# Hand-synchronised five-engine pipeline for a grouped 1-D convolution with residual, followed by a per-sample conditioned channel mix

A Trainium2 kernel in raw Bass, reviewed for correctness before it was run.

## The reference

~~~python
import numpy as np
import jax
import jax.numpy as jnp
def _softmax(x, axis=-1):
    return jax.nn.softmax(x, axis=axis)
def _gelu(x):
    return jax.nn.gelu(x, approximate=True)
def _silu(x):
    return jax.nn.silu(x)
def _sigmoid(x):
    return jax.nn.sigmoid(x)
def _layernorm(x, axis=-1, eps=1e-05):
    m = jnp.mean(x, axis=axis, keepdims=True)
    v = jnp.var(x, axis=axis, keepdims=True)
    return (x - m) / jnp.sqrt(v + eps)
def _scatter_add(tgt, idx, src, axis=0):
    return tgt.at[idx].add(src)
def _segment_sum(src, seg, n):
    return jax.ops.segment_sum(src, seg, n)
kernel_name = 'mk_cond_resid_d2_seqx_r4_3ade89'
def setup_inputs(seed: int=0):
    np.random.seed(seed)
    _w = jnp.asarray
    def _rec_inputs():
        import jax
        import jax.numpy as jnp
        _rk = jax.random.key(seed)
        x = -0.000125 + 0.9999 * jax.random.normal(jax.random.fold_in(_rk, 1), (128, 64, 1024), jnp.float32)
        _lenS = 64 - jax.random.randint(jax.random.fold_in(_rk, 7), (128,), 0, max(1, 64 // 4) + 1, jnp.int32)
        _lenS2 = 64 - jax.random.randint(jax.random.fold_in(_rk, 8), (128,), 0, max(1, 64 // 4) + 1, jnp.int32)
        cond_128 = 0.0061147 + 1.02565 * jax.random.normal(jax.random.fold_in(_rk, 11), (128, 128), jnp.float32)
        fside_S_0 = -0.022604 + 0.987366 * jax.random.normal(jax.random.fold_in(_rk, 12), (64,), jnp.float32)
        return (x, cond_128, fside_S_0)
    x, cond_128, fside_S_0 = _rec_inputs()
    def _L0_cond_setup():
        import jax, jax.numpy as jnp
        import numpy as np
        from jax import lax
        N, C_IN, L = (32, 64, 1024)
        C_OUT, K, GROUPS = (64, 9, 4)
        C_DIM, PAD, STRIDE = (128, 4, 1)
        key = jax.random.key(seed)
        k1, k2, k3, k4, k5 = jax.random.split(key, 5)
        x = jax.random.normal(k1, (N, C_IN, L), dtype=jnp.float32)
        c = jax.random.normal(k2, (N, C_DIM), dtype=jnp.float32)
        weight = jax.random.normal(k3, (C_OUT, C_IN // GROUPS, K), dtype=jnp.float32)
        c_weight = jax.random.normal(k4, (C_OUT, C_DIM), dtype=jnp.float32)
        bias = jax.random.normal(k5, (C_OUT,), dtype=jnp.float32)
        return {'x': x, 'c': c, 'weight': weight, 'c_weight': c_weight, 'bias': bias}
    _L0_cond_all = _L0_cond_setup()
    _L0_cond_in = {k: v for k, v in _L0_cond_all.items() if k in ('weight', 'c_weight')}
    del _L0_cond_all
    def _L1_cond_setup():
        import jax, jax.numpy as jnp
        import numpy as np
        K = 8
        T = 1.0
        D_EMBD = 128
        IN_C = 64
        OUT_C = 64
        BS = 32
        H = 1024
        HID = 128
        key = jax.random.key(seed)
        ks = jax.random.split(key, 10)
        s = lambda fan_in: 1.0 / np.sqrt(fan_in)
        return {'x': jax.random.normal(ks[0], (BS, IN_C, H), dtype=jnp.float32), 'embedding': jax.random.normal(ks[1], (BS, D_EMBD), dtype=jnp.float32), 'W0': jax.random.normal(ks[2], (D_EMBD, HID), dtype=jnp.float32) * s(D_EMBD), 'b0': jnp.zeros((HID,), dtype=jnp.float32), 'W1': jax.random.normal(ks[3], (HID, HID), dtype=jnp.float32) * s(HID), 'b1': jnp.zeros((HID,), dtype=jnp.float32), 'W2': jax.random.normal(ks[4], (HID, K), dtype=jnp.float32) * s(HID), 'b2': jnp.zeros((K,), dtype=jnp.float32), 'weight': jax.random.normal(ks[5], (K, OUT_C, IN_C, 1), dtype=jnp.float32) * s(IN_C), 'bias_k': jax.random.normal(ks[6], (K, OUT_C), dtype=jnp.float32) * 0.1}
    _L1_cond_all = _L1_cond_setup()
    _L1_cond_in = {k: v for k, v in _L1_cond_all.items() if k in ('W0', 'b0', 'W1', 'b1', 'W2', 'b2', 'weight', 'bias_k')}
    del _L1_cond_all
    return {'x': x, 'cond_128': cond_128, 'fside_S_0': fside_S_0, 'L0_cond_weight': _L0_cond_in['weight'], 'L0_cond_c_weight': _L0_cond_in['c_weight'], 'L1_cond_W0': _L1_cond_in['W0'], 'L1_cond_b0': _L1_cond_in['b0'], 'L1_cond_W1': _L1_cond_in['W1'], 'L1_cond_b1': _L1_cond_in['b1'], 'L1_cond_W2': _L1_cond_in['W2'], 'L1_cond_b2': _L1_cond_in['b2'], 'L1_cond_weight': _L1_cond_in['weight'], 'L1_cond_bias_k': _L1_cond_in['bias_k']}
def reference(x, cond_128, fside_S_0, L0_cond_weight, L0_cond_c_weight, L1_cond_W0, L1_cond_b0, L1_cond_W1, L1_cond_b1, L1_cond_W2, L1_cond_b2, L1_cond_weight, L1_cond_bias_k):
    import jax
    import jax.numpy as jnp
    def _L0_cond_ref(x, c, weight, c_weight, bias):
        import jax, jax.numpy as jnp
        import numpy as np
        from jax import lax
        N, C_IN, L = (32, 64, 1024)
        C_OUT, K, GROUPS = (64, 9, 4)
        C_DIM, PAD, STRIDE = (128, 4, 1)
        out = lax.conv_general_dilated(x, weight, window_strides=(STRIDE,), padding=[(PAD, PAD)], dimension_numbers=('NCH', 'OIH', 'NCH'), feature_group_count=GROUPS)
        ctx = jnp.einsum('nd,od->no', c, c_weight)
        out = out + ctx[:, :, None] + bias[None, :, None]
        return out
    def _L1_cond_ref(x, embedding, W0, b0, W1, b1, W2, b2, weight, bias_k):
        import jax, jax.numpy as jnp
        import numpy as np
        K = 8
        T = 1.0
        D_EMBD = 128
        IN_C = 64
        OUT_C = 64
        BS = 32
        H = 1024
        HID = 128
        h = jax.nn.gelu(embedding @ W0 + b0, approximate=False)
        h = jax.nn.gelu(h @ W1 + b1, approximate=False)
        att = jax.nn.softmax((h @ W2 + b2) / T, axis=-1)
        agg_w = jnp.einsum('bk,koi->boi', att, weight[..., 0])
        agg_b = att @ bias_k
        out = jnp.einsum('boi,bih->boh', agg_w, x) + agg_b[:, :, None]
        return out
    x = x + _L0_cond_ref(x, cond_128, L0_cond_weight, L0_cond_c_weight, fside_S_0)
    x = x + _L1_cond_ref(x, cond_128, L1_cond_W0, L1_cond_b0, L1_cond_W1, L1_cond_b1, L1_cond_W2, L1_cond_b2, L1_cond_weight, L1_cond_bias_k)
    return x
_drawn_inputs = setup_inputs
def setup_inputs(seed=0):
    import zlib
    import numpy as np
    out = dict(_drawn_inputs(seed))
    spreads = {'L1_cond_b0': (0.0, 0.607), 'L1_cond_b1': (0.0, 0.431), 'L1_cond_b2': (0.0, 0.337)}
    factors = {'L1_cond_bias_k': 28.039}
    for name, (base, spread) in spreads.items():
        noise = np.random.default_rng([zlib.crc32(name.encode()), seed]).standard_normal(out[name].shape)
        drawn = base * np.exp(spread * noise) if base else spread * noise
        out[name] = jnp.asarray(drawn.astype(out[name].dtype))
    for name, factor in factors.items():
        out[name] = (out[name] * factor).astype(out[name].dtype)
    return out
~~~

## The kernel

A first version; none has passed the check yet.

The kernel fuses both residual layers over 32 blocks of four samples. It moves x into a phase-by-channel layout with 32×32 vector transposes, and runs the 9-tap grouped convolution as split hi/lo float32r matmuls with the residual folded into the weights. It transposes back and applies a per-sample 64×64 mix matrix (attention-weighted experts plus identity), with all biases folded into one column per pair. Raw semaphores pipeline loads, transposes, splits, matmuls, evacuation and stores, so several blocks are in flight at once.

~~~python
from contextlib import ExitStack
import numpy as np
import concourse.bass as bass
from concourse import mybir
F32 = mybir.dt.float32
F32R = mybir.dt.float32r
I32 = mybir.dt.int32
ALU = mybir.AluOpType
ACT = mybir.ActivationFunctionType
AX = mybir.AxisListType
P = 128
NS, C, L = 128, 64, 1024
G, TAPS, PAD = 4, 9, 4
CG = C // G
KQ = 4
PH = 8
NJ = L // PH
JB = NJ // 32
CC = CG // KQ
SG = 2 * G
S = 4
NB = NS // S
PR = S // 2
NP = NS // 2
KE = 8
D = 128
XW = PAD + PR * L
TJ = NJ + 1
BANK = 512
def build(nc, x, cond_t, cw_t, fside, conv_w, w0, b0, w1, b1, w2, b2, mix_w, bias_k, consts, out):
    ctx = ExitStack()
    with ctx:
        def sb(name, shape, dt=F32):
            return ctx.enter_context(nc.sbuf_tensor(name, shape, dt))
        def ps(name, shape):
            return ctx.enter_context(nc.psum_tensor(name, shape, F32))
        def sem(name):
            return ctx.enter_context(nc.semaphore(name))
        xin = [sb(f"xin{i}", [P, XW]) for i in range(2)]
        xcol = sb("xcol", [P, PR * JB, PH, CC * SG])
        xph = [sb(f"xph{i}", [P, S, G, TJ]) for i in range(2)]
        xhi = [sb(f"xhi{i}", [P, S, G, TJ], F32R) for i in range(2)]
        xlo = [sb(f"xlo{i}", [P, S, G, TJ], F32R) for i in range(2)]
        ycol = sb("ycol", [P, PR * JB, PH * CC, 2, G])
        yz = sb("yz", [P, 4, PR, L])
        ynat = [yz[:, i] for i in range(2)]
        zout = [yz[:, 2 + i] for i in range(2)]
        mixw = yz[0:KE].rearrange("e a r l -> e (a r l)").rearrange("e (o p) -> e o p", p=P)
        mixt = sb("mixt", [P, CG, G, NS])
        mixv = [sb(f"mixv{i}", [P, PR, P]) for i in range(2)]
        wraw = sb("wraw", [P, 2, G, P])
        whi = sb("whi", [P, 2, G, P], F32R)
        wlo = sb("wlo", [P, 2, G, P], F32R)
        CW = 2 * P + P + C + 2 + SG
        cst = sb("cst", [P, CW])
        condt = sb("condt", [P, NS])
        cwt = sb("cwt", [P, P])
        w0s, w1s, w2s = sb("w0s", [P, D]), sb("w1s", [P, D]), sb("w2s", [P, KE])
        cols = sb("cols", [P, 3])
        b2s = sb("b2s", [1, KE])
        bks = sb("bks", [KE, P])
        ones = sb("ones", [1, P])
        zero = sb("zero", [P, PR, SG])
        h1, h2 = sb("h1", [P, NS]), sb("h2", [P, NS])
        negmax, esum, erec = sb("negmax", [P, 1]), sb("esum", [P, 1]), sb("erec", [P, 1])
        expv, att, attt = sb("expv", [P, KE]), sb("att", [P, KE]), sb("attt", [KE, NS])
        full = sb("full", [P, 2, NS])
        half = sb("half", [P, 2, NP])
        beta = sb("beta", [P, 2, NP])
        gam = [sb(f"gam{i}", [P, PR]) for i in range(2)]
        at = 0
        residual = cst[:, at:at + 2 * P].rearrange("p (b c) -> p b c", b=2); at += 2 * P
        ident = cst[:, at:at + P]; at += P
        same = cst[:, at:at + C]; at += C
        smask = cst[:, at:at + 2]; at += 2
        early = cst[:, at:at + SG].bitcast(I32)
        yps = [ps(f"yps{g}", [P, 2, PR * NJ]) for g in range(G)]
        zps = ps("zps", [P, L])
        gps = ps("gps", [P, BANK])
        sps = ps("sps", [P, BANK])
        x_in = [sem(f"x_in{i}") for i in range(2)]
        z_out = [sem(f"z_out{i}") for i in range(2)]
        p_in, pm_in, pw_in = sem("p_in"), sem("pm_in"), sem("pw_in")
        wrapped = sem("wrapped")
        cols_made = sem("cols_made")
        turned = sem("turned")
        edged = sem("edged")
        hi_made = sem("hi_made")
        lo_made = sem("lo_made")
        conv_done = sem("conv_done")
        ycol_made = sem("ycol_made")
        ynat_made = sem("ynat_made")
        mixv_made = sem("mixv_made")
        gam_mm = sem("gam_mm")
        gam_made = sem("gam_made")
        mix_done = sem("mix_done")
        z_made = sem("z_made")
        zeroed = sem("zeroed")
        w_sum, w_hi, w_lo = sem("w_sum"), sem("w_hi"), sem("w_lo")
        mm, gelu, sm, b_act, b_dve, agg_mm, agg_out = (sem(n) for n in (
            "mm", "gelu", "sm", "b_act", "b_dve", "agg_mm", "agg_out"))
        def x_rows(t, pair):
            return t.rearrange("(n s) (g c) l -> n c (s g) l", s=2, g=G)[bass.ds(pair, 1)].rearrange(
                "n c q l -> (n c) q l")
        block = ctx.enter_context(nc.Block())
        @block.sync
        def _(sp):
            def load(n, slot):
                if not (isinstance(n, int) and n < 2):
                    sp.wait_ge(cols_made, n - 1)
                for r in range(PR):
                    sp.dma_start(xin[slot][:, PAD + r * L:PAD + r * L + L], x_rows(x, 2 * n + r)).then_inc(x_in[slot], 16)
            def store(n, slot):
                for r in range(PR):
                    sp.wait_ge(z_made, 2 * n + r + 1)
                    sp.dma_start(x_rows(out, 2 * n + r), zout[slot][:, r]).then_inc(z_out[slot], 16)
            sp.dma_start(wraw[:], conv_w).then_inc(pw_in, 16)
            sp.dma_start(cst[:], consts).then_inc(pw_in, 16)
            load(0, 0)
            load(1, 1)
            load(2, 0)
            load(3, 1)
            with sp.Fori(0, NB // 2 - 2) as i:
                for c in range(2):
                    store(2 * i + c, c)
                    load(2 * i + c + 4, c)
            for n in range(NB - 4, NB):
                store(n, n % 2)
            for slot in range(2):
                sp.wait_ge(z_out[slot], 32 * (NB // 2))
        @block.gpsimd
        def _(pool):
            nc.gpsimd.memset(zero[:], 0.0).then_inc(zeroed, 1)
            for i in range(2):
                nc.gpsimd.memset(xph[i][:, :, :, NJ:TJ], 0.0).then_inc(zeroed, 1)
            nc.gpsimd.memset(ones[:], 1.0).then_inc(zeroed, 1)
            pool.wait_ge(w_hi, 1)
            nc.gpsimd.tensor_tensor(wlo[:], wraw[:], whi[:].bitcast(F32), ALU.subtract).then_inc(w_lo, 1)
            def low(n, slot):
                for h in range(2):
                    pool.wait_ge(hi_made, 2 * n + h + 1)
                    g = slice(2 * h, 2 * h + 2)
                    nc.gpsimd.tensor_tensor(xlo[slot][:, :, g], xph[slot][:, :, g], xhi[slot][:, :, g].bitcast(F32),
                                            ALU.subtract).then_inc(lo_made, 1)
            def matrices(n, slot):
                if not (isinstance(n, int) and n < 2):
                    pool.wait_ge(mix_done, 2 * n - 2)
                for r in range(PR):
                    nc.gpsimd.tensor_tensor(
                        mixv[slot][:, r].rearrange("p (c s g) -> p c s g", c=CG, s=2),
                        mixt[:, :, :, bass.ds(4 * n + 2 * r, 2)].rearrange("p c g s -> p c s g"),
                        smask.unsqueeze(1).unsqueeze(3).broadcast_to([P, CG, 2, G]),
                        ALU.mult).then_inc(mixv_made, 1)
            low(0, 0)
            low(1, 1)
            pool.wait_ge(agg_out, C // 4)
            matrices(0, 0)
            low(2, 0)
            matrices(1, 1)
            low(3, 1)
            matrices(2, 0)
            low(4, 0)
            with pool.Fori(1, NB // 2 - 2) as i:
                for c in range(2):
                    matrices(2 * i + c + 1, 1 - c)
                    low(2 * i + c + 3, 1 - c)
            matrices(NB - 3, 1)
            low(NB - 1, 1)
            matrices(NB - 2, 0)
            matrices(NB - 1, 1)
        @block.scalar
        def _(act):
            for k, (dst, src) in enumerate((
                    (condt, cond_t), (w0s, w0), (w1s, w1), (w2s, w2), (cwt, cw_t))):
                act.dma_start(dst[:], src).then_inc(p_in, 16)
            for k, src in enumerate((b0, b1, fside)):
                act.dma_start(cols[:, k:k + 1], src).then_inc(p_in, 16)
            act.dma_start(b2s[:], b2).then_inc(p_in, 16)
            act.dma_start(bks[:], bias_k).then_inc(pm_in, 16)
            act.dma_start(mixw, mix_w).then_inc(pm_in, 16)
            def wrap(n, slot):
                act.wait_ge(x_in[slot], 32 * (n // 2 + 1) if isinstance(n, int) else 16 * n + 32 - 16 * slot)
                nc.scalar.activation(xin[slot][:, 0:PAD], xin[slot][:, PR * L:], ACT.Copy).then_inc(wrapped, 1)
            def high(n, slot):
                act.wait_ge(edged, 3 * n + 3)
                for h in range(2):
                    if not (isinstance(n, int) and n < 2):
                        act.wait_ge(conv_done, 4 * n - 6 + 2 * h)
                    g = slice(2 * h, 2 * h + 2)
                    nc.scalar.activation(xhi[slot][:, :, g], xph[slot][:, :, g], ACT.Copy).then_inc(hi_made, 1)
            def evacuate(n, slot):
                for r in range(PR):
                    act.wait_ge(gam_mm, 2 * n + r + 1)
                    nc.scalar.activation(gam[slot][:, r:r + 1], gps[:, 2 * slot + r:2 * slot + r + 1], ACT.Identity,
                                         bias=beta[:, 1, bass.ds(2 * n + r, 1)]).then_inc(gam_made, 1)
                    act.wait_ge(gam_made, 2 * n + r + 1)
                    act.wait_ge(mix_done, 2 * n + r + 1)
                    if r == 0 and not (isinstance(n, int) and n < 2):
                        act.wait_ge(z_out[slot], 32 * (n // 2) if isinstance(n, int) else 16 * n - 16 * slot)
                    nc.scalar.activation(
                        zout[slot][:, r].rearrange("p (b j q) -> p b q j", b=JB, q=PH),
                        zps[:].rearrange("p (b q j) -> p b q j", b=JB, q=PH), ACT.Identity,
                        bias=gam[slot][:, r:r + 1]).then_inc(z_made, 1)
            def around(n, slot):
                wrap(n + 4, slot)
                evacuate(n, slot)
                high(n + 3, 1 - slot)
            act.wait_ge(w_sum, 1)
            nc.scalar.activation(whi[:], wraw[:], ACT.Copy).then_inc(w_hi, 1)
            wrap(0, 0)
            wrap(1, 1)
            act.wait_ge(p_in, 16 * 9)
            act.wait_ge(mm, 1)
            nc.scalar.activation(h1[:], sps[:, 0:NS], ACT.Gelu, bias=cols[:, 0:1]).then_inc(gelu, 1)
            act.wait_ge(mm, 2)
            nc.scalar.activation(h2[:], sps[:, NS:2 * NS], ACT.Gelu, bias=cols[:, 1:2]).then_inc(gelu, 1)
            act.wait_ge(sm, 1)
            nc.scalar.activation(expv[:], sps[:, 2 * NS:2 * NS + KE], ACT.Exp, bias=negmax[:],
                                 accum_out=esum[:]).then_inc(gelu, 1)
            act.wait_ge(mm, 4)
            nc.scalar.activation(attt[:], sps[0:KE, 3 * NS:4 * NS], ACT.Copy).then_inc(gelu, 1)
            nc.scalar.activation(full[:, 0], gps[:, 0:NS], ACT.Identity, bias=cols[:, 2:3]).then_inc(b_act, 1)
            act.wait_ge(mm, 5)
            nc.scalar.activation(full[:, 1], gps[:, NS:2 * NS], ACT.Copy).then_inc(b_act, 1)
            high(0, 0)
            high(1, 1)
            wrap(2, 0)
            high(2, 0)
            wrap(3, 1)
            act.wait_ge(b_dve, 4)
            for n in range(2):
                around(n, n)
            with act.Fori(1, NB // 2 - 2) as i:
                for c in range(2):
                    around(2 * i + c, c)
            evacuate(NB - 4, 0)
            high(NB - 1, 1)
            for n in range(NB - 3, NB):
                evacuate(n, n % 2)
        @block.vector
        def _(dve):
            def columns(n, slot):
                dve.wait_ge(wrapped, n + 1)
                if not (isinstance(n, int) and n < 1):
                    dve.wait_ge(turned, 2 * n)
                nc.vector.transpose(
                    xcol[:].rearrange("q b p c -> q (b p c)"),
                    xin[slot][:, 0:PR * L].rearrange("q (b j p) -> q b p j", j=32, p=PH)).then_inc(cols_made, 1)
            def phases(n, slot, r):
                if r == 0:
                    dve.wait_ge(cols_made, n + 1)
                    if isinstance(n, int) and n < 2:
                        dve.wait_ge(zeroed, 4)
                    else:
                        dve.wait_ge(lo_made, 2 * n - 2)
                nc.vector.transpose(
                    xph[slot][:, 2 * r:2 * r + 2, :, 0:NJ].rearrange("q s g (b j) -> q b (s g) j", j=32),
                    xcol[:, JB * r:JB * r + JB].rearrange("q b p (c h) -> q b h (p c)", c=CC)).then_inc(turned, 1)
            def edges(n, slot):
                dve.wait_ge(pw_in, 32)
                dve.wait_ge(turned, 2 * n + 2)
                v = xph[slot][:].rearrange("q (r s) g j -> q r (s g) j", r=PR)
                for r in range(PR):
                    nc.vector.copy_predicated(v[:, r, :, NJ], early, v[:, (r + 1) % PR, :, 0]).then_inc(edged, 1)
                dve.wait_ge(zeroed, 4)
                dve.wait_ge(edged, 3 * n + 2)
                nc.vector.copy_predicated(v[:, :, :, 0], early.unsqueeze(1).broadcast_to([P, PR, SG]),
                                          zero[:]).then_inc(edged, 1)
            def y_columns(n, g):
                dve.wait_ge(conv_done, 4 * n + g + 1)
                if g == 0 and not (isinstance(n, int) and n < 1):
                    dve.wait_ge(ynat_made, n)
                nc.vector.transpose(ycol[:, :, :, :, g].rearrange("q b c s -> q s b c"),
                                    yps[g][:].rearrange("q s (b j) -> q s b j", j=32)).then_inc(ycol_made, 1)
            def y_natural(n, slot):
                dve.wait_ge(ycol_made, 4 * n + 4)
                if not (isinstance(n, int) and n < 2):
                    dve.wait_ge(mix_done, 2 * n - 2)
                nc.vector.transpose(ynat[slot].rearrange("q r c -> q (r c)"),
                                    ycol[:].rearrange("q b c s g -> q (b c s g)")).then_inc(ynat_made, 1)
            def ahead(n, slot):
                columns(n, slot)
                phases(n, slot, 0)
                phases(n, slot, 1)
                edges(n, slot)
            dve.wait_ge(pw_in, 32)
            nc.vector.tensor_tensor(wraw[:], wraw[:], residual.unsqueeze(2).broadcast_to([P, 2, G, P]),
                                    ALU.add).then_inc(w_sum, 1)
            ahead(0, 0)
            dve.wait_ge(mm, 3)
            nc.vector.tensor_reduce(negmax[:], sps[:, 2 * NS:2 * NS + KE], AX.X, ALU.max, negate=True).then_inc(sm, 1)
            dve.wait_ge(gelu, 3)
            nc.vector.reciprocal(erec[:], esum[:]).then_inc(sm, 1)
            dve.wait_ge(sm, 2)
            nc.vector.tensor_scalar(att[:], expv[:], erec[:], None, ALU.mult).then_inc(sm, 1)
            dve.wait_ge(b_act, 2)
            for k in range(2):
                nc.vector.tensor_scalar(half[:, k], full[:, k, 0::2], smask[:, 0:1], None, ALU.mult).then_inc(b_dve, 1)
            for k in range(2):
                dve.wait_ge(b_dve, 1 + k)
                nc.vector.scalar_tensor_tensor(out=beta[:, k], in0=full[:, k, 1::2], scalar=smask[:, 1:2],
                                               in1=half[:, k], op0=ALU.mult, op1=ALU.add).then_inc(b_dve, 1)
            for a in range(C // 4):
                dve.wait_ge(agg_mm, a + 1)
                nc.vector.tensor_tensor(
                    mixt[:].rearrange("p c g b -> p (c g) b")[:, 4 * a:4 * a + 4],
                    yps[a % G][:].rearrange("p s (o b) -> p (s o) b", b=NS),
                    same[:, 4 * a:4 * a + 4].unsqueeze(2).broadcast_to([P, 4, NS]), ALU.add).then_inc(agg_out, 1)
            ahead(1, 1)
            ahead(2, 0)
            def step(n, slot, more=True):
                y_columns(n, 0)
                if more:
                    columns(n + 3, 1 - slot)
                y_columns(n, 1)
                if more:
                    phases(n + 3, 1 - slot, 0)
                y_columns(n, 2)
                if more:
                    phases(n + 3, 1 - slot, 1)
                y_columns(n, 3)
                if more:
                    edges(n + 3, 1 - slot)
                y_natural(n, slot)
            for n in range(2):
                step(n, n)
            with dve.Fori(1, NB // 2 - 2) as i:
                for c in range(2):
                    step(2 * i + c, c)
            step(NB - 4, 0)
            for n in range(NB - 3, NB):
                step(n, n % 2, more=False)
        @block.tensor
        def _(pe):
            pe.wait_ge(p_in, 16 * 9)
            nc.tensor.matmul(sps[:, 0:NS], w0s[:], condt[:], start=True, stop=True).then_inc(mm, 1)
            nc.tensor.matmul(gps[:, 0:NS], cwt[:], condt[:], start=True, stop=True)
            pe.wait_ge(gelu, 1)
            nc.tensor.matmul(sps[:, NS:2 * NS], w1s[:], h1[:], start=True, stop=True).then_inc(mm, 1)
            pe.wait_ge(gelu, 2)
            pe.wait_ge(zeroed, 4)
            nc.tensor.matmul(sps[:, 2 * NS:2 * NS + KE], h2[:], w2s[:], start=True, stop=False)
            nc.tensor.matmul(sps[:, 2 * NS:2 * NS + KE], ones[:], b2s[:], start=False, stop=True).then_inc(mm, 1)
            pe.wait_ge(sm, 3)
            pe.wait_ge(pw_in, 32)
            nc.tensor.matmul(sps[0:KE, 3 * NS:4 * NS], att[:], ident, start=True, stop=True).then_inc(mm, 1)
            pe.wait_ge(gelu, 4)
            pe.wait_ge(pm_in, 32)
            pe.wait_ge(b_act, 1)
            nc.tensor.matmul(gps[:, NS:2 * NS], bks[:], attt[:], start=True, stop=True).then_inc(mm, 1)
            for a in range(C // 4):
                if a >= G:
                    pe.wait_ge(agg_out, a - G + 1)
                for o in range(4):
                    last = nc.tensor.matmul(
                        yps[a % G][:, o // 2, o % 2 * NS:o % 2 * NS + NS], mixw[:, 4 * a + o], attt[:],
                        start=True, stop=True)
                last.then_inc(agg_mm, 1)
            pe.wait_ge(w_lo, 1)
            pe.wait_ge(agg_out, C // 4)
            def conv(n, slot, g):
                if g % 2 == 0:
                    pe.wait_ge(lo_made, 2 * n + g // 2 + 1)
                if not (isinstance(n, int) and n < 1):
                    pe.wait_ge(ycol_made, 4 * n - 3 + g)
                parts = [(wlo, xhi), (whi, xlo), (whi, xhi)]
                for i, (w, v) in enumerate(parts):
                    for b in range(2):
                        last = nc.tensor.matmul(yps[g][:].rearrange("p s (r j) -> p s r j", r=PR), w[:, b, g],
                                                v[slot][:, :, g, b:b + NJ].rearrange("p (r s) j -> p s r j", r=PR),
                                                start=i + b == 0, stop=i == 2 and b == 1)
                last.then_inc(conv_done, 1)
            def mix(n, slot, r):
                if r == 0:
                    pe.wait_ge(ynat_made, n + 1)
                pe.wait_ge(mixv_made, 2 * n + r + 1)
                if isinstance(n, int) and n + r < 1:
                    pe.wait_ge(b_act, 2)
                else:
                    pe.wait_ge(gam_made, 2 * n + r)
                nc.tensor.matmul(gps[:, 2 * slot + r:2 * slot + r + 1], mixv[slot][:, r], beta[:, 0, bass.ds(2 * n + r, 1)],
                                 start=True, stop=True).then_inc(gam_mm, 1)
                if not (isinstance(n, int) and n < 1 and r == 0):
                    pe.wait_ge(z_made, 2 * n + r)
                for h in range(2):
                    cut = slice(BANK * h, BANK * h + BANK)
                    last = nc.tensor.matmul(zps[:, cut], mixv[slot][:, r], ynat[slot][:, r, cut], start=True, stop=True)
                last.then_inc(mix_done, 1)
            def both(n, slot):
                conv(n, slot, 0)
                mix(n - 1, 1 - slot, 0)
                conv(n, slot, 1)
                conv(n, slot, 2)
                mix(n - 1, 1 - slot, 1)
                conv(n, slot, 3)
            for g in range(G):
                conv(0, 0, g)
            pe.wait_ge(b_dve, 4)
            both(1, 1)
            both(2, 0)
            with pe.Fori(1, NB // 2 - 1) as i:
                both(2 * i + 1, 1)
                both(2 * i + 2, 0)
            both(NB - 1, 1)
            mix(NB - 1, 1, 0)
            mix(NB - 1, 1, 1)
def constants():
    k, r = np.arange(P) // 32, np.arange(P) % 32
    phase, cc = r // CC, r % CC
    alike = (k[:, None] == k) & (cc[:, None] == cc)
    gap = phase[:, None] - phase
    residual = [alike & (gap == TAPS // 2), alike & (gap + PH == TAPS // 2)]
    c, s, g = np.arange(P) // SG, np.arange(P) // G % 2, np.arange(P) % G
    o = np.arange(C)
    same = (c[:, None] == o // G) & (g[:, None] == o % G)
    smask = s[:, None] == np.arange(2)
    early = np.repeat((phase < PAD)[:, None], SG, 1)
    return np.concatenate([*residual, np.eye(P) > 0, same, smask, early], 1).astype(np.float32)
def rows(v):
    v = v.reshape(-1, G, CG).transpose(0, 2, 1)[:, :, None, :]
    return np.broadcast_to(v, (v.shape[0], CG, 2, G)).reshape(-1, P)
def conv_places(w):
    w = w.reshape(G, KQ, CC, KQ, CC, TAPS).transpose(3, 4, 0, 1, 2, 5)
    at = np.zeros((KQ, PH, CC, 2, G, KQ, PH, CC), w.dtype)
    for b in range(2):
        for p in range(PH):
            for q in range(PH):
                if 0 <= p - q + PH * b < TAPS:
                    at[:, p, :, b, :, :, q, :] = w[..., p - q + PH * b]
    return at.reshape(P, 2, G, P)
def kernel(**inputs):
    import concourse.bacc as bacc
    from concourse.bass_utils import run_bass_kernel_spmd
    a = {n: np.asarray(v) for n, v in inputs.items()}
    mix_w = a["L1_cond_weight"].reshape(KE, G, CG, C).transpose(0, 2, 1, 3).reshape(KE * C, C)
    arrays = {
        "x": a["x"], "cond_t": a["cond_128"].T, "cw_t": rows(a["L0_cond_c_weight"].T),
        "fside": rows(a["fside_S_0"]).T, "conv_w": conv_places(a["L0_cond_weight"]),
        "w0": a["L1_cond_W0"], "b0": a["L1_cond_b0"][:, None], "w1": a["L1_cond_W1"], "b1": a["L1_cond_b1"][:, None],
        "w2": a["L1_cond_W2"], "b2": a["L1_cond_b2"][None], "mix_w": rows(mix_w).reshape(KE, C, P),
        "bias_k": rows(a["L1_cond_bias_k"]), "consts": constants(),
    }
    arrays = {f"in_{n}": np.ascontiguousarray(v) for n, v in arrays.items()}
    nc = bacc.Bacc("TRN2", target_bir_lowering=False, num_devices=1)
    args = [nc.dram_tensor(n, v.shape, mybir.dt.from_np(v.dtype), kind="ExternalInput").ap() for n, v in arrays.items()]
    args.append(nc.dram_tensor("out", (NS, C, L), F32, kind="ExternalOutput").ap())
    build(nc, *args)
    r = run_bass_kernel_spmd(nc, [arrays], core_ids=[0])
    return r.results[0]["out"]
~~~

## The check

The check is the build for the chip, then a run in the instruction-level simulator with its race detector on. The run must end, and the outputs must be finite and agree with the reference within bounds. The ways it can end:

A. it passes
B. a data race: two accesses to the same memory (SBUF, PSUM or DRAM) that nothing orders, a PSUM bank conflict among them
C. a semaphore race: a wait that different increments can meet, or an increment or clear that is not ordered with a wait and can change what the wait sees
D. deadlock or hang: instructions wait on each other for ever, whether the build finds the cycle, the simulator stops, or the run times out
E. NaN or inf turns up in an output or on the way
F. wrong values: finite, but they differ from the reference by more than the check allows
G. a read of memory that was never written or still holds another tile's data, or an access out of bounds
H. the build refuses the kernel: no space, an operand or instruction that the hardware rules do not allow, or a check of the builder such as low-precision accumulation
I. the chip stops the program with an error

## The review, before the run

**Layout and arithmetic.**
- `columns` then `phases` put x on partition (k, phase, cc). This agrees with `conv_places`, whose tap is `p - q + PH * b`.
- The wrap of four elements and the three `copy_predicated` calls give each pair its own tail in column `NJ` and zeros at the head.
- `y_columns` and `y_natural` return to (c, s, g) with free order (r, jb, q, j). The `zout` rearrange undoes that order.
- `mixv` is block-diagonal over s through `smask`, and `same` supplies the residual. `gam` = M·beta0 + beta1 is right.

**Space.** SBUF comes to about 170 KB per partition. PSUM is 4 + 2 + 1 + 1 = 8 banks.

**PSUM ordering.**
- `yps[g]`: conv waits `ycol_made >= 4n-3+g`, which is exactly `y_columns(n-1, g)`.
- `zps`: PE waits `z_made >= 2n+r`.
- `gps`: PE waits `gam_made >= 2n+r`, so ACT has left the bank.
- `sps` in setup alternates through `mm`, `gelu` and `sm`.
- Start flags: only `i + b == 0` starts a conv group, and each group has its own bank.

**SBUF reuse.**
- `xin`: load n waits `cols_made >= n-1`.
- `xcol`: `columns` waits `turned >= 2n`.
- `xph`: `phases` waits `lo_made >= 2n-2`.
- `xhi` and `xlo`: `high` waits `conv_done >= 4n-6+2h`; `low` follows through `hi_made`.
- `mixv` and `ynat` wait `mix_done >= 2n-2`; `zout` waits `z_out`.
- `mixw` aliases `yz`, but DVE has seen `agg_mm` reach 16 before the first `ynat` write.

**Semaphores.** `p_in` gets nine DMAs against `16 * 9`; `pw_in` and `pm_in` get two each. Compute semaphores each have one incrementing engine. A later load cannot satisfy an earlier `x_in` wait, because it is issued only after `columns` of that slot.

**Trip counts.** Taking the end as exclusive, every engine covers blocks 0..31 once: loads 4..31, `wrap` 4..31, `high` 3..31, `low` 5..31.

**Progress: the place that deserves the least trust.** ACT and SP are in-order streams, so the order of waits within each matters.

SP issues `load(0, 0)` to `load(3, 1)`, then enters `Fori(0, NB // 2 - 2)`. Its first trip does `store(2 * i + c, c)` before `load(2 * i + c + 4, c)`. So `load(4, 0)` sits behind `store(0, 0)`, which blocks on `sp.wait_ge(z_made, 2 * n + r + 1)`, that is `z_made >= 1` and then `>= 2`.

`z_made` is incremented only in ACT's `evacuate`. The first call is inside `around(0, 0)`, whose body is `wrap(n + 4, slot)`, then `evacuate(n, slot)`, then `high(n + 3, 1 - slot)`. So ACT first runs `wrap(4, 0)`, which waits `x_in[0] >= 32 * (4 // 2 + 1) = 96`.

Each load adds two DMAs of 16, so 32. Slot 0 has received blocks 0 and 2 only, which makes 64. The remaining 32 come from `load(4, 0)`.

The cycle is:
- SP waits for `z_made >= 1` before `load(4, 0)`.
- ACT waits for `load(4, 0)` before `evacuate(0, 0)`.

No other engine loads `xin` or increments `z_made`, so nothing breaks it. Four blocks are preloaded, yet ACT needs the fifth before it retires the first. Wrapping after `evacuate`, or issuing the load before the store, would remove the cycle.

Everything before this point does progress. The setup chain completes, `ahead(0..2)` and `step(0)` have their `wrapped` counts (four by then), `conv(0)` finishes, and `mix(0)` r=0 can fill `zps`. ACT never comes to evacuate it.

**Before the stall.** The build could object to unequal shapes of equal size: `x_rows` gives [16, 8, 1024] against a [128, 1024] tile, and `columns` transposes a 4-D input into a flat output. No unordered access shows in the setup; same-engine dependences are guarded by `cols_made`, `turned`, `edged`, `b_dve` and `sm`. The hi/lo split leaves numerics sound, but no output gets that far.

Chances: A 3%, B 3%, C 1%, D 82%, E 1%, F 1%, G 1%, H 7%, I 1%.

Forecast: D

## The result

The version deadlocked.

~~~text
DeadlockException: Deadlock detected!
simulate(): machine quiescent with 37 timeline(s) still parked — deadlock:
  core 0 I-1014: parked on DeviceAcquire { device: Engine { engine: PE, component: WAIT_STAGE }, role: OTHER, parts: DeviceParts { mask: 65535, mode: 0 } }
  core 0 I-1014: parked on SemWait { wait: SyncWait { sync_type: semaphore, id: 118, ant_name: Some("gam_made"), wait_mode: sem_ge_imm, wait_value: Some(1), wait_reg: None }, receive_overhead_ns: 29 }
  core 0 I-1016: parked on DeviceAcquire { device: Engine { engine: PE, component: WAIT_STAGE }, role: OTHER, parts: DeviceParts { mask: 65535, mode: 0 } }
  core 0 I-1017: parked on DeviceAcquire { device: Engine { engine: PE, component: WAIT_STAGE }, role: OTHER, parts: DeviceParts { mask: 65535, mode: 0 } }
  core 0 I-1019: parked on DeviceAcquire { device: Engine { engine: PE, component: WAIT_STAGE }, role: OTHER, parts: DeviceParts { mask: 65535, mode: 0 } }
  core 0 I-1020: parked on DeviceAcquire { device: Engine { engine: PE, component: WAIT_STAGE }, role: OTHER, parts: DeviceParts { mask: 65535, mode: 0 } }
  core 0 I-1021: parked on DeviceAcquire { device: Engine { engine: PE, component: WAIT_STAGE }, role: OTHER, parts: DeviceParts { mask: 65535, mode: 0 } }
  core 0 I-1022: parked on DeviceAcquire { device: Engine { engine: PE, component: WAIT_STAGE }, role: OTHER, parts: DeviceParts { mask: 65535, mode: 0 } }
  core 0 I-1023: parked on DeviceAcquire { device: Engine { engine: PE, component: WAIT_STAGE }, role: OTHER, parts: DeviceParts { mask: 65535, mode: 0 } }
  core 0 I-1290: parked on SemWait { wait: SyncWait { sync_type: semaphore, id: 120, ant_name: Some("z_made"), wait_mode: sem_ge_reg, wait_value: None, wait_reg: Some("SP_tmp_73") }, receive_overhead_ns: 0 }
  core 0 I-191: parked on SemWait { wait: SyncWait { sync_type: semaphore, id: 111, ant_name: Some("hi_made"), wait_mode: sem_ge_imm, wait_value: Some(7), wait_reg: None }, receive_overhead_ns: 35 }
  core 0 I-193: parked on DeviceAcquire { device: Engine { engine: Pool, component: WAIT_STAGE }, role: OTHER, parts: DeviceParts { mask: 65535, mode: 0 } }
  core 0 I-195: parked on DeviceAcquire { device: Engine { engine: Pool, component: WAIT_STAGE }, role: OTHER, parts: DeviceParts { mask: 65535, mode: 0 } }
  core 0 I-196: parked on DeviceAcquire { device: Engine { engine: Pool, component: WAIT_STAGE }, role: OTHER, parts: DeviceParts { mask: 65535, mode: 0 } }
  core 0 I-198: parked on DeviceAcquire { device: Engine { engine: Pool, component: WAIT_STAGE }, role: OTHER, parts: DeviceParts { mask: 65535, mode: 0 } }
[cut]
~~~

## The repair

A later version passed the same check. Against the failing version:

~~~diff
--- before.py
+++ after.py
@@ -27,7 +27,7 @@
 XW = PAD + PR * L
 TJ = NJ + 1
 BANK = 512
-def build(nc, x, cond_t, cw_t, fside, conv_w, w0, b0, w1, b1, w2, b2, mix_w, bias_k, consts, out):
+def build(nc, x, cond_t, cw_t, fside, conv_w, w0, b0, w1, b1, w2, b2, mix_w, bias_k, consts, edge_bits, out):
     ctx = ExitStack()
     with ctx:
         def sb(name, shape, dt=F32):
@@ -51,7 +51,7 @@
         wraw = sb("wraw", [P, 2, G, P])
         whi = sb("whi", [P, 2, G, P], F32R)
         wlo = sb("wlo", [P, 2, G, P], F32R)
-        CW = 2 * P + P + C + 2 + SG
+        CW = 2 * P + P + C + 2
         cst = sb("cst", [P, CW])
         condt = sb("condt", [P, NS])
         cwt = sb("cwt", [P, P])
@@ -60,7 +60,7 @@
         b2s = sb("b2s", [1, KE])
         bks = sb("bks", [KE, P])
         ones = sb("ones", [1, P])
-        zero = sb("zero", [P, PR, SG])
+        ebits = sb("ebits", [P, 2], I32)
         h1, h2 = sb("h1", [P, NS]), sb("h2", [P, NS])
         negmax, esum, erec = sb("negmax", [P, 1]), sb("esum", [P, 1]), sb("erec", [P, 1])
         expv, att, attt = sb("expv", [P, KE]), sb("att", [P, KE]), sb("attt", [KE, NS])
@@ -72,8 +72,7 @@
         residual = cst[:, at:at + 2 * P].rearrange("p (b c) -> p b c", b=2); at += 2 * P
         ident = cst[:, at:at + P]; at += P
         same = cst[:, at:at + C]; at += C
-        smask = cst[:, at:at + 2]; at += 2
-        early = cst[:, at:at + SG].bitcast(I32)
+        smask = cst[:, at:at + 2];
         yps = [ps(f"yps{g}", [P, 2, PR * NJ]) for g in range(G)]
         zps = ps("zps", [P, L])
         gps = ps("gps", [P, BANK])
@@ -116,23 +115,21 @@
                     sp.dma_start(x_rows(out, 2 * n + r), zout[slot][:, r]).then_inc(z_out[slot], 16)
             sp.dma_start(wraw[:], conv_w).then_inc(pw_in, 16)
             sp.dma_start(cst[:], consts).then_inc(pw_in, 16)
+            sp.dma_start(ebits[:], edge_bits).then_inc(pw_in, 16)
             load(0, 0)
             load(1, 1)
             load(2, 0)
             load(3, 1)
             with sp.Fori(0, NB // 2 - 2) as i:
                 for c in range(2):
+                    load(2 * i + c + 4, c)
                     store(2 * i + c, c)
-                    load(2 * i + c + 4, c)
             for n in range(NB - 4, NB):
                 store(n, n % 2)
             for slot in range(2):
                 sp.wait_ge(z_out[slot], 32 * (NB // 2))
         @block.gpsimd
         def _(pool):
-            nc.gpsimd.memset(zero[:], 0.0).then_inc(zeroed, 1)
-            for i in range(2):
-                nc.gpsimd.memset(xph[i][:, :, :, NJ:TJ], 0.0).then_inc(zeroed, 1)
             nc.gpsimd.memset(ones[:], 1.0).then_inc(zeroed, 1)
             pool.wait_ge(w_hi, 1)
             nc.gpsimd.tensor_tensor(wlo[:], wraw[:], whi[:].bitcast(F32), ALU.subtract).then_inc(w_lo, 1)
@@ -249,23 +246,20 @@
             def phases(n, slot, r):
                 if r == 0:
                     dve.wait_ge(cols_made, n + 1)
-                    if isinstance(n, int) and n < 2:
-                        dve.wait_ge(zeroed, 4)
-                    else:
+                    if not (isinstance(n, int) and n < 2):
                         dve.wait_ge(lo_made, 2 * n - 2)
                 nc.vector.transpose(
                     xph[slot][:, 2 * r:2 * r + 2, :, 0:NJ].rearrange("q s g (b j) -> q b (s g) j", j=32),
                     xcol[:, JB * r:JB * r + JB].rearrange("q b p (c h) -> q b h (p c)", c=CC)).then_inc(turned, 1)
             def edges(n, slot):
-                dve.wait_ge(pw_in, 32)
+                v = xph[slot][:].bitcast(I32).rearrange("q (r s) g j -> q r (s g) j", r=PR)
                 dve.wait_ge(turned, 2 * n + 2)
-                v = xph[slot][:].rearrange("q (r s) g j -> q r (s g) j", r=PR)
                 for r in range(PR):
-                    nc.vector.copy_predicated(v[:, r, :, NJ], early, v[:, (r + 1) % PR, :, 0]).then_inc(edged, 1)
-                dve.wait_ge(zeroed, 4)
+                    nc.vector.tensor_scalar(v[:, r, :, NJ], v[:, (r + 1) % PR, :, 0], ebits[:, 0:1], None,
+                                            ALU.bitwise_and).then_inc(edged, 1)
                 dve.wait_ge(edged, 3 * n + 2)
-                nc.vector.copy_predicated(v[:, :, :, 0], early.unsqueeze(1).broadcast_to([P, PR, SG]),
-                                          zero[:]).then_inc(edged, 1)
+                nc.vector.tensor_scalar(v[:, :, :, 0], v[:, :, :, 0], ebits[:, 1:2], None,
+                                        ALU.bitwise_and).then_inc(edged, 1)
             def y_columns(n, g):
                 dve.wait_ge(conv_done, 4 * n + g + 1)
                 if g == 0 and not (isinstance(n, int) and n < 1):
@@ -283,7 +277,7 @@
                 phases(n, slot, 0)
                 phases(n, slot, 1)
                 edges(n, slot)
-            dve.wait_ge(pw_in, 32)
+            dve.wait_ge(pw_in, 48)
             nc.vector.tensor_tensor(wraw[:], wraw[:], residual.unsqueeze(2).broadcast_to([P, 2, G, P]),
                                     ALU.add).then_inc(w_sum, 1)
             ahead(0, 0)
@@ -338,11 +332,11 @@
             pe.wait_ge(gelu, 1)
             nc.tensor.matmul(sps[:, NS:2 * NS], w1s[:], h1[:], start=True, stop=True).then_inc(mm, 1)
             pe.wait_ge(gelu, 2)
-            pe.wait_ge(zeroed, 4)
+            pe.wait_ge(zeroed, 1)
             nc.tensor.matmul(sps[:, 2 * NS:2 * NS + KE], h2[:], w2s[:], start=True, stop=False)
             nc.tensor.matmul(sps[:, 2 * NS:2 * NS + KE], ones[:], b2s[:], start=False, stop=True).then_inc(mm, 1)
             pe.wait_ge(sm, 3)
-            pe.wait_ge(pw_in, 32)
+            pe.wait_ge(pw_in, 48)
             nc.tensor.matmul(sps[0:KE, 3 * NS:4 * NS], att[:], ident, start=True, stop=True).then_inc(mm, 1)
             pe.wait_ge(gelu, 4)
             pe.wait_ge(pm_in, 32)
@@ -414,8 +408,8 @@
     o = np.arange(C)
     same = (c[:, None] == o // G) & (g[:, None] == o % G)
     smask = s[:, None] == np.arange(2)
-    early = np.repeat((phase < PAD)[:, None], SG, 1)
-    return np.concatenate([*residual, np.eye(P) > 0, same, smask, early], 1).astype(np.float32)
+    ebits = -np.stack([phase < PAD, phase >= PAD], 1).astype(np.int32)
+    return np.concatenate([*residual, np.eye(P) > 0, same, smask], 1).astype(np.float32), ebits
 def rows(v):
     v = v.reshape(-1, G, CG).transpose(0, 2, 1)[:, :, None, :]
     return np.broadcast_to(v, (v.shape[0], CG, 2, G)).reshape(-1, P)
@@ -433,12 +427,13 @@
     from concourse.bass_utils import run_bass_kernel_spmd
     a = {n: np.asarray(v) for n, v in inputs.items()}
     mix_w = a["L1_cond_weight"].reshape(KE, G, CG, C).transpose(0, 2, 1, 3).reshape(KE * C, C)
+    consts, ebits = constants()
     arrays = {
         "x": a["x"], "cond_t": a["cond_128"].T, "cw_t": rows(a["L0_cond_c_weight"].T),
         "fside": rows(a["fside_S_0"]).T, "conv_w": conv_places(a["L0_cond_weight"]),
         "w0": a["L1_cond_W0"], "b0": a["L1_cond_b0"][:, None], "w1": a["L1_cond_W1"], "b1": a["L1_cond_b1"][:, None],
         "w2": a["L1_cond_W2"], "b2": a["L1_cond_b2"][None], "mix_w": rows(mix_w).reshape(KE, C, P),
-        "bias_k": rows(a["L1_cond_bias_k"]), "consts": constants(),
+        "bias_k": rows(a["L1_cond_bias_k"]), "consts": consts, "ebits": ebits,
     }
     arrays = {f"in_{n}": np.ascontiguousarray(v) for n, v in arrays.items()}
     nc = bacc.Bacc("TRN2", target_bir_lowering=False, num_devices=1)
~~~

## Which parts matter

Each of these was run through the same check:

- only the part of the repair at lines 125 to 135 (from `store(2 * i + c, c)`) of the failing version: deadlocked, as before
- only the part of the repair at lines 341 to 345 (from `pe.wait_ge(zeroed, 4)`) of the failing version: failed with a data race ("RaceCondition: Single-core race (core 0) / READ(ones) without proper synchronization with prior op WRITE(ones) which is Pool instruction #8, but this READ is only synchronized with Pool instructions through #5. / Prior Instruction I-170 :  PL Memset out=[dt.float32@ones_set:[[128, 1], [1, 128]]] mode=Const constant=1065353216  update:S[zeroed]++1")
- the repair without its part at lines 63 to 119 (from `zero = sb("zero", [P, PR, SG])`) of the failing version: was refused by the build ("IndexError: slice (Some(450), Some(458), None) for dimension 1 is out of range [0, 450] for [128, 450] /   line 442, in kernel: build(nc, *args) /   line 76, in build: early = cst[:, at:at + SG].bitcast(I32)")
- the repair without its part at lines 341 to 345 (from `pe.wait_ge(zeroed, 4)`) of the failing version: deadlocked, as before

## Why

The fault is a two-engine cycle between the sync and scalar streams, both of which run in code order.

**Sync stream.** After the four preloads, the loop body is `store(2 * i + c, c)` and then `load(2 * i + c + 4, c)`. On the first trip with c = 0 that is `store(0, 0)` followed by `load(4, 0)`. The store's first wait is `sp.wait_ge(z_made, 2 * n + r + 1)`, which is `z_made >= 1`.

**Scalar stream.** `around(0, 0)` runs `wrap(n + 4, slot)`, then `evacuate(n, slot)`, then `high(n + 3, 1 - slot)`. `wrap(4, 0)` waits for `x_in[0] >= 32 * (4 // 2 + 1) = 96`. Each load adds 32, and slot 0 has received only blocks 0 and 2, so the count stops at 64. The missing 32 come from `load(4, 0)`.

The scalar stream therefore waits for `load(4, 0)`, which stands behind the store. The store waits for `z_made`, which only `evacuate` increments, and `evacuate(0, 0)` stands behind the wrap.

**The message fits.**
- A PE instruction is parked on `gam_made` at value 1. That is `mix(0, 0, 1)`, whose wait is `2 * n + r` = 1. So `mix(0, 0, 0)` has been issued, and `evacuate(0, 0)` has not made its first column.
- SP is parked on `z_made` with a register value. Since `gam_made` is still 0, `z_made` is 0 too, so this is the first store.
- Pool's I-191 waits for `hi_made` at 7, which is `low(3, 1)`. It needs `high(3, 1)`, the last call of `around(0, 0)`.

All three trace back to a scalar stream that has not passed `wrap(4, 0)`. The scalar engine's own entry is not among the printed lines, so its position is found by elimination. PE has passed its own `b_dve` wait of 4, and `load(3, 1)` precedes the loop.

**The repair.** Moving `load(2 * i + c + 4, c)` in front of the store removes the cycle. The load still waits for `cols_made >= n - 1`, here 3, which `ahead(2, 0)` supplies. This is a cure: the reuse guards of `xin` and `zout` stay as they were.

The rest of the repair replaces `copy_predicated` with `bitwise_and`, drops three memsets, and adds the `ebits` load. None of those lines touches this cycle. The `zeroed` and `pw_in` counts change because the memsets and the load changed.

**What the part runs say.** None isolates the swap.
- The part at lines 125 to 135 also deletes the memsets of `zero` and `xph`. That leaves one increment of `zeroed` against waits of 4, so a deadlock follows by count whatever the load order.
- The repair without lines 341 to 345 keeps `pe.wait_ge(zeroed, 4)` against one increment, which hangs in the same way.
- Lines 341 to 345 alone let `zeroed >= 1` be met by the first memset, so `ones` is read unordered.
- The repair without lines 63 to 119 is refused because `early` indexes past the narrowed `cst`.

By the code, the swap is the part of the repair that removes this cycle; the swap alone was not run. Whether the version with `copy_predicated` would then pass on races and values is not settled.

## On a chip

It would hang there too. The cycle consists of semaphore waits in two in-order streams in the code, and the Trainium skill's "Debugging Trainium Hangs" names an unsatisfiable set of semaphore waits as a cause of kernel hangs. No chip run is shown.

## The review in hindsight

The review was right. What decided it was placing each wait in its own stream and then counting: `x_in[0]` must reach 96 for `wrap(4, 0)`, blocks 0 and 2 give 64, and `load(4, 0)` stands behind a store that waits for `z_made >= 1`.

It also said that "`mix(0)` r=0 can fill `zps`. ACT never comes to evacuate it." The PE entry parked on `gam_made` at value 1 agrees with that. Its line "issuing the load before the store, would remove the cycle" matches the swap in the repair, though the swap by itself was not run. The other remedy it named, wrapping after `evacuate`, was not run either.

## What to carry to other kernels

In a hand-synchronised pipeline, compare the prefetch depth that each stream assumes: four preloaded blocks cannot feed a consumer that asks for the fifth before it retires the first, when the loader issues the fifth only after the first is retired. For the first loop trip, write each engine's calls in order and check that every wait's increments stand ahead of anything that waits back on that engine. When initialisers that increment a semaphore are removed, change every wait on it in the same step: here a wait left at 4 deadlocked, and a wait lowered to 1 with the memsets kept became a race.
